# A change to a kernel

A Trainium2 kernel in raw Bass. Each change is traced through the code before it is run; then its result is given, and at the end why.

## The inputs

The reference program's inputs, by name, type and shape:

~~~text
x: float32 [8, 128, 512]
ctx_4096: float32 [8, 128, 512]
L0_ffn_weight: float32 [512, 512]
L0_ffn_bias: float32 [512]
L1_xattn_Wq: float32 [512, 4096]
L1_xattn_bq: float32 [4096]
L1_xattn_Wkv: float32 [512, 2048]
L1_xattn_bkv: float32 [2048]
L1_xattn_Wo: float32 [4096, 512]
L1_xattn_bo: float32 [512]
L1_ffn_W_base: float32 [512, 512]
L1_ffn_b_base: float32 [512]
L1_ffn_W_gate: float32 [8, 512]
L1_ffn_W_thr: float32 [512]
L1_ffn_b_thr: float32 [1]
L1_ffn_A_w: float32 [8, 16, 512]
L1_ffn_B_w: float32 [8, 512, 16]
L2_xattn_Wt: float32 [128, 128]
L2_xattn_Wp: float32 [128, 128]
L2_xattn_Wg: float32 [128, 128]
L2_xattn_Wz: float32 [128, 16]
L2_xattn_gn_w: float32 [128]
L2_xattn_gn_b: float32 [128]
L2_ffn_up: float32 [16, 32, 128]
L2_ffn_down: float32 [16, 128, 32]
L2_ffn_perm: int32 [512]
L3_xattn_Wq: float32 [4096, 512]
L3_xattn_Wk: float32 [1024, 512]
L3_xattn_Wv: float32 [1024, 512]
L3_xattn_Wd: float32 [512, 4096]
L3_ffn_w1: float32 [1376, 512]
L3_ffn_w2: float32 [1376, 512]
L3_ffn_w3: float32 [512, 1376]
~~~

## The kernel

This version passes the check below. Parts that the changes do not touch are left out, as marked.

~~~python
from collections import namedtuple
from contextlib import ExitStack
import numpy as np
import concourse.bass as bass
from concourse import mybir
ALU = mybir.AluOpType
ACT = mybir.ActivationFunctionType
AX = mybir.AxisListType
F32, F32R, I32 = mybir.dt.float32, mybir.dt.float32r, mybir.dt.int32
P = 128
D = 512
K_CH = D // P
N_BATCH = 8
# ... lines 14 to 19 left out
class Steps:
    def __init__(self, sem, names):
        self.sem, self.names, self.at = sem, list(names), 0
    def done(self, instruction, name):
        assert self.names[self.at % len(self.names)] == name, (self.names[self.at % len(self.names)], name)
        self.at += 1
        instruction.then_inc(self.sem, 1)
    def value(self, name, k):
        return k * len(self.names) + (self.names.index(name) + 1)
def both(stage, *more):
    return [(s, j) for j in (0, 1) for s in (stage, *more)]
def hi_lo(t, *index):
    return [t[(slice(None), a) + index] for a in (0, 1)]
def product(pe, out, lhs, rhs, first=True, last=True):
    terms = [(a, b) for l, r in zip(lhs, rhs) for n, a in enumerate(l) for m, b in enumerate(r) if n + m < 2]
    for t, (a, b) in enumerate(terms):
        i = pe.matmul(out, a, b, start=first and t == 0, stop=last and t == len(terms) - 1)
    return i
# ... lines 38 to 51 left out
        self.var, self.rstd, self.tmp = (sb(name + x, [P, 2]) for x in ("_var", "_rstd", "_tmp"))
# ... lines 53 to 100 left out
def sign_shift(bound):
# ... lines 102 to 104 left out
    for i in range(1, 4096):
        s = f(1 + i / 1024)
        low, high = f(s * b), f(s * above)
# ... lines 108 to 113 left out
def wide(t):
# ... lines 115 to 125 left out
class SignedTiles:
# ... lines 127 to 129 left out
    def __init__(self, nc, stack, held, name, codes, first, total):
        self.src, self.dst = codes
        self.first, self.total = first, total
        sb = lambda n, shape, dt=F32: stack.enter_context(nc.sbuf_tensor(name + n, shape, dt))
        sem = lambda n: held.enter_context(nc.semaphore(name + n))
# ... lines 135 to 139 left out
        self.s_in, self.s_scaled, self.s_sign, self.s_step, self.s_coded, self.s_out = (
            sem(n) for n in ("in", "scaled", "sign", "step", "coded", "out"))
# ... lines 142 to 184 left out
class SharedTiles:
    PER = 2
    UNITS = 8
    SIGNS = 14
    def __init__(self, nc, stack, held, name, codes, first, total):
        self.src, self.dst = codes
        self.first, self.total = first, total
        sb = lambda n, shape: stack.enter_context(nc.sbuf_tensor(name + n, shape, F32))
        sem = lambda n: held.enter_context(nc.semaphore(name + n))
# ... lines 194 to 198 left out
        self.s_in, self.s_scaled, self.s_sign, self.s_step, self.s_coded, self.s_out = (
            sem(n) for n in ("in", "scaled", "sign", "step", "coded", "out"))
# ... lines 201 to 243 left out
QUAD = 4
class QuadNorm:
    def __init__(self, sb, name):
        self.stats = sb(name + "_stats", [P, QUAD, 6])
        self.mv = sb(name + "_mean_var", [P, QUAD, 2])
        self.var, self.rstd, self.tmp = (sb(name + x, [P, QUAD]) for x in ("_var", "_rstd", "_tmp"))
    def rates(self, dve, xs):
        for j in range(QUAD):
            dve.bn_stats(self.stats[:, j], xs[j])
        dve.drain()
        self.rates_of_stats(dve)
    def rates_of_stats(self, dve):
        for j in range(QUAD):
            dve.bn_aggr(self.mv[:, j], self.stats[:, j])
        dve.drain()
        dve.tensor_scalar(self.var[:], self.mv[:, :, 1], EPS, None, ALU.add)
        dve.drain()
        inverse_root(dve, self.rstd[:], self.var[:], self.tmp[:])
    def apply(self, dve, out, x, j):
        return dve.tensor_scalar(out, x, self.mv[:, j, 0:1], self.rstd[:, j:j + 1], ALU.subtract, ALU.mult)
# ... lines 264 to 268 left out
        at = next(threads[t], None)
# ... lines 270 to 275 left out
    for at in thread:
        yield time + at
Programs = namedtuple("Programs", "sync gpsimd tensor scalar vector")
def correlation_and_quantized_ffn(nc, held, resid, xnT, w):
    NAMES = ["qa", "qb", "va", "vb", "voa", "vob", "woa", "wob", "icorr", "ieven", "iodd"]
    SPEC = ("va", "vb", "voa", "vob")
    LATER, PITCH = 15.0, 30.0
    PAD = 1500
    START = {"cs": (0.0, PITCH), "spec": (8.0, PITCH), "xs": (9.0, PITCH), "spec2": (11.5, PITCH), "rates1": (0.0, 0), "q": (15.0, PITCH),
# ... lines 285 to 288 left out
    PREPARED = {"dft": -4.0, "w8max": 16.6, "w8row": 16.7, "w8all": 16.8, "w8": 16.9}
    Q = range(QUAD)
    B = range(N_BATCH)
    def at(b, name):
        start, pitch = START[name]
        return start + pitch * (b % QUAD) + LATER * (b // QUAD)
    with ExitStack() as stack:
        sb = lambda name, shape, dt=F32: stack.enter_context(nc.sbuf_tensor("a_" + name, shape, dt))
        sem = lambda name: held.enter_context(nc.semaphore("a_" + name))
        two = lambda name, shape, dt=F32: [sb(f"{name}{t}", shape, dt) for t in (0, 1)]
        xn, xs = two("xn", [P, 2, D]), two("xs", [P, 2, 2, D], F32R)
        w8 = sb("w8", [P, K_CH, D], F32R)
        bias8, ident = sb("bias8", [P, D]), sb("ident", [P, P])
        norm = [QuadNorm(sb, f"norm{t}") for t in (0, 1)]
# ... lines 303 to 314 left out
        neg, wsum, wrec = sb("neg", [P, N_BATCH, 4]), sb("wsum", [P, 4]), sb("wrec", [P, N_BATCH, 4])
        top8, next8, ninth = sb("top8", [P, 4, 8]), sb("next8", [P, 4, 8]), sb("ninth", [P, 4, 8])
        cut, cut2 = sb("cut", [P, 4, P + 8]), sb("cut2", [P, 4, P + 8])
        ctx_in, cs = [ctx_in0, sb("ctx_in1", [P, 2, D])], [cs0, sb("cs1", [P, 2, 2, D], F32R)]
# ... lines 319 to 325 left out
        bank = lambda b, n: ps[:, QUAD * (b // QUAD) + n]
# ... lines 327 to 335 left out
        chunk = lambda c: slice(c * P, (c + 1) * P)
        s_ident, s_dft_in, s_w8_in, s_bias = sem("ident"), sem("dft_in"), sem("w8_in"), sem("bias")
# ... lines 338 to 346 left out
        dve_s = Steps(sem("dve"), ordered(q="prod", top="neg mask", wT="wT", we="we", wo="wo", x1="x1", xT="xT", x2="x2", xnT="xnT"))
        pool_s = Steps(sem("pool"), ordered(cs="cs", xs="xs", prod="psum plow", even="even", wesum="we welow", wosum="wo wolow", xT="x1b"))
        steps = {"pe": pe_s, "act": act_s, "dve": dve_s, "pool": pool_s}
        def waits(eng, b, *names):
            for who, name in names:
                s = steps[who]
                eng.wait_ge(s.sem, s.value((name, b), 0))
# ... lines 354 to 383 left out
                done(pool.tensor_tensor(halves(cs, b)[1], slot(ctx_in, b), halves(cs, b)[0], ALU.subtract), "cs")
                yield at(b, "xs")
                waits(pool, b, ("act", "xs"))
                done(pool.tensor_tensor(halves(xs, b)[1], slot(xn, b), halves(xs, b)[0], ALU.subtract), "xs")
# ... lines 388 to 403 left out
                    done(pool.tensor_tensor(wprod(b, part)[1], t[:, 0], wprod(b, part)[0], ALU.subtract), n + "low")
# ... lines 405 to 410 left out
        def tensor(pe):
# ... lines 412 to 418 left out
            def chain(b):
                done = lambda i, name: pe_s.done(i, (name, b))
                first, j = b // QUAD * QUAD, b % QUAD
                def turn(out, src, *wanted):
                    waits(pe, b, *wanted)
                    for c in range(4):
                        i = pe.transpose(out[:, chunk(c)], src(c), ident[:])
                    return i
# ... lines 427 to 548 left out
        def vector(dve):
# ... lines 550 to 574 left out
            def quad(t):
                n = norm[t]
                def rates():
# ... lines 578 to 591 left out
            def chain(b):
# ... lines 593 to 635 left out
                waits(dve, b, ("pe", "out"), ("act", "xn1"))
# ... lines 637 to 644 left out
                done(dve.scalar_tensor_tensor(x(b), bank(b, 2 + b % 2), w8_scale[:], x(b), ALU.mult, ALU.add), "x2")
# ... lines 646 to 651 left out
        def ready(eng, n):
            waits(eng, QUAD - 1 if n == 0 else N_BATCH - 1, ("dve", "xnT") if n == 3 else ("pe", "out"))
            if n == 2:
                waits(eng, QUAD - 1, ("dve", "xnT"))
    return Programs(sync, gpsimd, tensor, scalar, vector), ready
def grouped_attention(nc, held, T, READ, PITCH, LOWS, tag, resid, xnT, ctxT_dram, w, tables, codes, signed, shared, ready):
    rope = tables is not None
    biased = w.get("bq") is not None
    n_groups, n_heads = w["wq"].shape[0], w["wq"].shape[1]
    units = n_groups * N_BATCH
    scale = float(HEAD_DIM) ** -0.5
    HALF = 4
    TILES = 2
    RAW = 3
    WEIGHTS = [("q", 0), ("q", 1), ("q", 2), ("q", 3), ("k", 0), ("v", 0), ("o", 0), ("o", 1), ("o", 2), ("o", 3)]
    PER = len(WEIGHTS)
    with ExitStack() as stack:
        sb = lambda name, shape, dt=F32: stack.enter_context(nc.sbuf_tensor(tag + name, shape, dt))
        ps = lambda name, shape: stack.enter_context(nc.psum_tensor(tag + name, shape, F32))
        sem = lambda name: held.enter_context(nc.semaphore(tag + name))
# ... lines 672 to 674 left out
        if signed:
            st = SignedTiles(nc, stack, held, tag + "st_", codes, *signed)
        pt = SharedTiles(nc, stack, held, tag + "pt_", codes, *shared)
# ... lines 678 to 681 left out
        raw = sb("raw", [P, RAW, D])
        wq = sb("wq", [P, 2, n_heads, K_CH, P], F32R)
        wk = sb("wk", [P, 2, K_CH, P], F32R)
        with nc.sbuf_tensor(tag + "ctx_pad", [P, K_CH, N_BATCH * P], F32), nc.sbuf_tensor(tag + "ctx_raw", [P, K_CH, N_BATCH * P], F32) as ctx_raw:
# ... lines 686 to 697 stand in the diff
        qT = [sb("qT0", [P, 2, n_heads, HALF, P], F32R), qT1]
        kT0, vv0 = sb("kT0", [P, 2, HALF, P], F32R), sb("vv0", [P, 2, HALF, P], F32R)
        kT, vv = [kT0, sb("kT1", [P, 2, HALF, P], F32R)], [vv0, sb("vv1", [P, 2, HALF, P], F32R)]
# ... lines 701 to 706 stand in the diff
        sums = sb("sums", [P, 2, n_heads])
        recip = sb("recip", [P, 2, n_heads])
        ps_job = ps("ps_job", [P, 2, 512])
        ps_s = ps("ps_s", [P, 2, n_heads, P])
# ... lines 711 to 714 left out
        s_const = sem("const")
        s_raw, act_w, s_w = [sem(f"raw{j}") for j in range(RAW)], sem("act_w"), sem("w")
        pe_s, pe_t, pe_q, pe_kv, pe_o, pe_pv = (sem("pe_" + x) for x in ("s", "t", "q", "kv", "o", "pv"))
        act_vt, pe_vt = sem("act_vt"), sem("pe_vt")
        if biased:
            s_xb, s_bk = sem("xb"), sem("bk")
        act_t, act_e, act_q, act_kv, act_o = (sem("act_" + x) for x in ("t", "e", "q", "kv", "o"))
        dve_m, dve_t, dve_n, dve_q, dve_kv, dve_x, dve_o = (
# ... lines 723 to 757 left out
        EARLY = {-4: -20.0, -3: -18.0, -2: -10.0, -1: -5.0}
        def at(c, x):
            return T + 10.0 * c + x if c >= 0 else T + EARLY[c] + 0.2 * x
# ... lines 761 to 770 left out
        def sync(sp):
            def load(n):
# ... lines 773 to 777 left out
                dst = raw[:, n % RAW] if kind == "o" else raw[:, n % RAW].rearrange("p (k d) -> p k d", k=K_CH)
                sp.dma_start(dst, src).then_inc(s_raw[n % RAW], 16)
            def weights():
# ... lines 781 to 814 left out
        def split_lows(eng):
            for kind, n in SPLITS:
                yield split_at(kind, n) + 0.7
                if kind == "w":
                    high, dst, src = weight_parts(n)
# ... lines 820 to 824 left out
        def gpsimd(pool):
# ... lines 826 to 829 left out
            def low(n):
                high, dst, src = weight_parts(n)
# ... lines 832 to 958 left out
        def scalar(act):
# ... lines 960 to 963 left out
            def weight_high(n):
                dst, _, src = weight_parts(n)
# ... lines 966 to 1051 left out
        def vector(dve):
            def low(dst, src, high, bias=None):
# ... lines 1054 to 1069 left out
            for c in range(-HALF, units + 2):
# ... lines 1071 to 1092 left out
                if jobs_at(c) and rope and i > 1:
                    yield at(c, 2.3)
                    if i == 2:
                        dve.wait_ge(act_kv, kv_before(c))
                        low(kT[nhalf][:, 1], roped[:, (rots - 1) % 2], kT[nhalf][:, 0]).then_inc(dve_kv, 1)
                    else:
                        q_low(q_before(c) - 1, qT[nhalf], roped[:, (rots - 1) % 2], 3)
                if q_jobs(c) and rope:
                    yield at(c, 2.8)
                    if c == -HALF:
                        dve.wait_ge(s_const, 16 * n_const)
# ... lines 1104 to 1106 left out
                if valid(c, 0):
# ... lines 1108 to 1110 left out
                    dve.tensor_tensor(prob[:, c % 2], ps_s[:, c % 2], recip[:, c % 2].unsqueeze(2).broadcast_to([P, n_heads, P]),
                                      ALU.mult).then_inc(dve_n, 1)
                yield at(c, 4.2)
                if values_turn_at(c):
                    dve.wait_ge(act_kv, kv_before(c))
                    low(vv[1 - nhalf][:, 1], four(BANK_V), vv[1 - nhalf][:, 0]).then_inc(dve_kv, 1)
# ... lines 1117 to 1121 left out
                if jobs_at(c) and i == 1 and not rope:
                    dve.wait_ge(act_kv, kv_before(c) + 1)
                    low(kT[nhalf][:, 1], four(BANK_K), kT[nhalf][:, 0], k_bias(c)).then_inc(dve_kv, 1)
# ... lines 1125 to 1134 left out
                if valid(c, 2):
# ... lines 1136 to 1139 left out
                    dve.tensor_tensor(x_b, ps_o[:, c % 2], x_b, ALU.add).then_inc(dve_x, 1)
# ... lines 1141 to 1143 left out
                yield at(c, 9.5)
                if valid(c, 1):
                    dve.wait_ge(act_o, c)
# ... lines 1147 to 1157 stand in the diff
    GATES = E + 1
    NL = E * R + GATES + 1
# ... lines 1160 to 1204 stand in the diff
        xp = [xp0, sb("xp1", [P, 2, 4, QUAD * P], F32R)]
        g_sb = [g_sb0, g_sb1]
# ... lines 1207 to 1216 stand in the diff
        flat = lambda v: v if len(v.shape) == 2 else v.rearrange("p k n -> p (k n)")
        sources = {"wg": (wg, small[:, 2], s_small, 11), "wm": (wm, ps[:, 0, 0:P], s_wm, 0), "wp": (wp, small[:, 3], s_small, 11),
                   "wl": (wl, raw[:, 0, 0:low_cols], s_wide, 3), "wB": (wB, raw[:, 0, low_cols:low_cols + D], s_wide, 3),
                   "up": (up, raw[:, 0, low_cols + D:low_cols + D + up_cols], s_wide, 3), "wb": (wb, raw[:, 1], s_wb, 1),
                   "down": (down, raw[:, 2], s_down, 4)}
        def of(*names):
            return [(n, j) for n in names for j in J]
# ... lines 1224 to 1227 left out
                acted += ([("yT", c - 1)] if h % 4 == 3 and c else []) + [("gelu", h)] + ([("acts", h - 1)] if h else [])
        pe_s = [Steps(sem(f"pe{t}"), [(n, j) for j in J for n in ("g", "y")] + of("t1", "low") + [("hT", 0)] + of("ffn", "p")
                      + [("grp", 0)] + of("y2", "t3", "pick") + ups + [("down", 3)] + of("out", "t4")) for t in (0, 1)]
# ... lines 1231 to 1237 stand in the diff
        steps = {"pe": pe_s, "act": act_s, "dve": dve_s, "pool": pool_s}
        def waits(eng, t, *names):
            for who, name, j in names:
                s = steps[who][t]
                eng.wait_ge(s.sem, s.value((name, j), 0))
        def prepared(eng, name):
            eng.wait_ge(s_split, SPLIT.index(name) + 1)
# ... lines 1245 to 1247 left out
        xs = lambda t, a, j: high_low[t][a][:, j]
        four = lambda v: v.rearrange("p (c t) -> p c t", c=4)
        chunk = lambda c: slice(c * P, (c + 1) * P)
# ... lines 1251 to 1258 stand in the diff
                sp.dma_start(small[16 * g:16 * g + 16, 1, 16 * g:16 * g + 16], w["wz"][g]).then_inc(s_small, 16)
# ... lines 1260 to 1284 stand in the diff
                for j in J:
                    yield at(t, "cs", j)
# ... lines 1287 to 1295 stand in the diff
                    yield at(t, "xs", j)
                    waits(pool, t, ("act", "xs", j))
                    done(pool.tensor_tensor(xs(t, 1, j), xn[t][:, j % 2], xs(t, 0, j), ALU.subtract), ("xs", j))
                    done(pool.tensor_tensor(x[t][j], x[t][j], ctx_in[t][:, j], ALU.add), ("xc", j))
                for h in H:
                    yield at(t, "up", h + 1)
                    waits(pool, t, ("act", "acts", h))
# ... lines 1303 to 1333 stand in the diff
                    if j == 0:
                        prepared(pe, "wl")
                    waits(pe, t, ("dve", "t1", j))
                    done(product(pe, bank(t, j)[:, 0:NL], [[xT(t, a, j)[:, c] for a in (0, 1)] for c in range(K_CH)],
                                 [hi_lo(wl, c) for c in range(K_CH)]), ("low", j))
                yield at(t, "hT")
# ... lines 1340 to 1346 stand in the diff
                    if j == 3:
                        waits(pe, t, ("dve", "hT", 0))
                    product(pe, bank(t, (j + 1) % 4), [[xT(t, a, j)[:, c] for a in (0, 1)] for c in range(K_CH)],
                            [hi_lo(wb, c) for c in range(K_CH)], last=False)
                    waits(pe, t, ("dve", "hT", 0))
                    done(product(pe, bank(t, (j + 1) % 4), [hi_lo(hT[t], j)], [hi_lo(wB)], first=False), ("ffn", j))
                for j in J:
                    yield at(t, "p", j)
                    waits(pe, t, ("pool", "xs", j))
                    done(product(pe, bank(t, j), [hi_lo(wp)], [[xs(t, a, j) for a in (0, 1)]]), ("p", j))
                yield at(t, "grp")
                waits(pe, t, ("dve", "row", 0))
                done(pe.matmul(bank(t, 3)[:, 0:3 * QUAD], group_ones[:], row[t][:].rearrange("p b s -> p (b s)"), start=True, stop=True), ("grp", 0))
                for j in J:
                    if j == 3:
                        yield at(t, "y2", j)
                        waits(pe, t, ("dve", "grp", 0))
                    done(product(pe, bank(t, j), [hi_lo(wm)], [hi_lo(cs[t], j)]), ("y2", j))
                yield from turn("t3", "xn3")
                for c in range(4):
                    yield at(t, "pick", c)
                    if c == 0:
                        pe.wait_ge(s_pick, 1)
                        prepared(pe, "down")
                        waits(pe, t, ("dve", "t3", 3))
                    done(product(pe, bank(t, c), [[pick[:, kc, chunk(c)]] for kc in range(K_CH)],
                                 [[high_low[t][a][:, kc] for a in (0, 1)] for kc in range(K_CH)]), ("pick", c))
                def up_one(h):
                    c, r = divmod(h, 4)
                    rows = slice(32 * r, 32 * r + 32)
                    waits(pe, t, ("dve", "pick", c if h >= 3 else h))
# ... lines 1378 to 1380 left out
                def down_one(c):
                    waits(pe, t, ("pool", "acts", 4 * c + 3), ("dve", "yT", c - 1) if c else ("dve", "pick", 3))
# ... lines 1383 to 1391 left out
                for j in J:
# ... lines 1393 to 1395 left out
                    done(product(pe, bank(t, j), [[xT(t, a, j)[:, c] for a in (0, 1)] for c in range(4)], [[pickT[:, c]] for c in range(4)]), ("out", j))
                yield from turn("t4", "xn4")
            yield from in_order(thread(0), thread(1))
        def scalar(act):
# ... lines 1400 to 1405 stand in the diff
            def thread(t):
                done = act_s[t].done
                def turned(name):
# ... lines 1409 to 1412 left out
                for j in J:
                    yield at(t, "cs", j)
                    act.wait_ge(s_ctx[t], 16)
                    done(act.copy(cs[t][:, 0, j], ctx_in[t][:, j]), ("cs", j))
# ... lines 1417 to 1434 stand in the diff
                    waits(act, t, ("dve", "xn2", j))
                    done(act.copy(xs(t, 0, j), xn[t][:, j % 2]), ("xs", j))
                for j in J:
# ... lines 1438 to 1440 left out
                    waits(act, t, ("pe", "y2", j))
                    done(act.activation(bank(t, j), bank(t, j), ACT.Identity, bias=g_b[t][:, j:j + 1], scale=g_a[t][:, j:j + 1]), ("yn", j))
                yield from turned("t3")
                for c in range(4):
                    yield at(t, "pick", c)
                    waits(act, t, ("pe", "pick", c))
                    done(act.copy(xp[t][:, 0, c], bank(t, c)), ("pick", c))
                def gelu(h):
                    waits(act, t, ("pe", "up", h))
# ... lines 1450 to 1452 left out
                def high(h):
                    waits(act, t, ("act", "gelu", h))
                    if h >= 4:
                        waits(act, t, ("pe", "down", h // 4 - 1))
                    done(act.copy(acts[t][:, 0, h % 4], act_f[t][:, h % 4]), ("acts", h))
                def y_high(c):
                    waits(act, t, ("pe", "down", c))
# ... lines 1460 to 1469 left out
                yield at(t, "down", 3)
                y_high(3)
                yield from turned("t4")
# ... lines 1473 to 1480 stand in the diff
                dve.drain()
                for c in range(K_CH):
                    dve.tensor_scalar(pick[:, c], perm_row[:], iota_col[:, c:c + 1], None, ALU.is_equal)
                    i = dve.tensor_scalar(pickT[:, c], iota_row[:], perm_col[:, c:c + 1], None, ALU.is_equal)
                i.then_inc(s_pick, 1)
            def prepare():
                for name in PREPARED:
# ... lines 1488 to 1493 stand in the diff
                    dve.tensor_tensor(flat(dst[:, 1]), src, flat(dst[:, 0]), ALU.subtract).then_inc(s_split, 1)
            def thread(t):
                done = dve_s[t].done
                def apply(name, j):
                    done(norm[t].apply(dve, xn[t][:, j % 2], x[t][j], j), (name, j))
                def low(name, j):
                    waits(dve, t, ("act", name, j))
                    done(dve.tensor_tensor(xT(t, 1, j), four(bank(t, j)), xT(t, 0, j), ALU.subtract), (name, j))
                def turned(made, name, ready):
# ... lines 1503 to 1505 left out
                    for j in J:
                        yield at(t, name, j)
                        if j < 2:
                            waits(dve, t, ("pe", name, j))
# ... lines 1510 to 1525 stand in the diff
                dve.drain()
                dve.tensor_copy(row[t][:, :, 1], ymv[t][:, :, 0])
                dve.tensor_tensor(row[t][:, :, 2], ymv[t][:, :, 0], ymv[t][:, :, 0], ALU.mult)
# ... lines 1529 to 1532 left out
                waits(dve, t, ("pe", "low", 3))
# ... lines 1534 to 1537 left out
                waits(dve, t, ("act", "gates", 0))
# ... lines 1539 to 1555 left out
                dve.reciprocal(wsum[t][:], wsum[t][:])
                dve.drain()
                dve.scalar_tensor_tensor(weights[t][:], weights[t][:], 2.0, wide(wsum[t][:], E), ALU.mult, ALU.mult)
                dve.drain()
                done(dve.tensor_tensor(hw[t].rearrange("p j (e r) -> p j e r", e=E), ps_low[:, :, 0:E * R].rearrange("p j (e r) -> p j e r", e=E),
                                       weights[t][:].unsqueeze(3).broadcast_to([P, QUAD, E, R]), ALU.mult), ("hw", 0))
                yield at(t, "hT")
                waits(dve, t, ("act", "hT", 0))
                done(dve.tensor_tensor(hT[t][:, 1], four(bank(t, 0)), hT[t][:, 0], ALU.subtract), ("hT", 0))
                for j in J:
                    yield at(t, "ffn", j)
                    waits(dve, t, ("pe", "ffn", j), ("pool", "xb", j))
                    done(dve.tensor_tensor(x[t][j], bank(t, (j + 1) % 4), x[t][j], ALU.add), ("x1", j))
# ... lines 1569 to 1573 left out
                for j in (2, 3):
                    yield at(t, "xs", j)
                    waits(dve, t, ("act", "xs", j - 2), ("pool", "xs", j - 2))
# ... lines 1577 to 1582 left out
                done(dve.tensor_copy(gtmp[t][:], row[t][:, :, 0]), ("row", 0))
                yield at(t, "grp")
                waits(dve, t, ("pe", "grp", 0))
                done(dve.tensor_copy(grp[t][:].rearrange("p b s -> p (b s)"), bank(t, 3)[:, 0:3 * QUAD]), ("grp", 0))
# ... lines 1587 to 1609 left out
                    done(dve.tensor_tensor(x[t][j], bank(t, j), x[t][j], ALU.add), ("x2", j))
# ... lines 1611 to 1617 left out
                    done(dve.tensor_tensor(xp[t][:, 1, c], bank(t, c), xp[t][:, 0, c], ALU.subtract), ("pick", c))
# ... lines 1619 to 1635 left out
def swiglu(nc, held, resid, xnT, scratch, ident_dram, out, codes, signed, shared, before):
    w1d, w2d, w3d = scratch
    HID = w1d.shape[0]
    NH = (HID + P - 1) // P
    HALF = 4
    TOK = HALF * P
    rows = [min(P, HID - P * c) for c in range(NH)]
# ... lines 1643 to 1657 left out
    with ExitStack() as stack:
        sb = lambda name, shape, dt=F32: stack.enter_context(nc.sbuf_tensor("e_" + name, shape, dt))
        sem = lambda name: held.enter_context(nc.semaphore("e_" + name))
# ... lines 1661 to 1664 left out
        ident = sb("ident", [P, P])
        norm = [QuadNorm(sb, f"norm{t}") for t in (0, 1)]
        ps = stack.enter_context(nc.psum_tensor("e_ps", [P, 8, 512], F32))
        with ExitStack() as once:
            st = SignedTiles(nc, once, held, "e_st_", codes, *signed)
            pt = SharedTiles(nc, once, held, "e_pt_", codes, *shared)
            xn_ring = once.enter_context(nc.sbuf_tensor("e_xn", [P, HALF, D], F32))
            xn = lambda b: xn_ring[:, b % HALF]
        w3 = sb("w3", [P, 2, NH, D], F32R)
        s_in, s_id, s_turn, s_high, s_low = [sem(f"in{i}") for i in range(SLOTS)], sem("id"), sem("turn"), sem("high"), sem("low")
        s_xn, s_pair, s_silu, s_hid, s_hhigh, s_hlow = (sem(n) for n in ("xn", "pair", "silu", "hid", "hhigh", "hlow"))
        s_down, s_x, s_out = sem("down"), sem("x"), sem("out")
# ... lines 1677 to 1688 left out
            return n if kind == "w" else 2 * NH + n
        def pair(c, half):
            return (2 * c + half) % PAIRS
# ... lines 1692 to 1698 stand in the diff
                if at >= SLOTS:
                    last = ("w", at - SLOTS) if at - SLOTS < 2 * NH else ("rest", at - SLOTS - 2 * NH)
                    sp.wait_ge(s_turn, turn_index[last] + 1)
                if kind == "w":
                    c = n // 2
                    sp.dma_start(nat[0:rows[c], at % SLOTS], (w1d, w2d)[n % 2][c * P:c * P + rows[c], :]).then_inc(s_in[at % SLOTS], 16)
                else:
                    sp.dma_start(nat[:, at % SLOTS].rearrange("p (q h) -> p q h", q=4)[:, :, 0:rows[n]],
                                 w3d.rearrange("(q p) h -> p q h", p=P)[:, :, n * P:n * P + rows[n]]).then_inc(s_in[at % SLOTS], 16)
            def weights():
# ... lines 1709 to 1726 left out
            for b in range(N_BATCH):
                sp.wait_ge(s_x, b + 1)
                sp.dma_start(out[b], resid[:, b]).then_inc(s_out, 16)
            sp.wait_ge(s_out, 16 * N_BATCH)
# ... lines 1731 to 1735 left out
        def tensor(pe):
# ... lines 1737 to 1758 left out
            def gates():
# ... lines 1760 to 1769 left out
            def downs():
                for b in range(N_BATCH):
# ... lines 1772 to 1778 left out
                    product(pe, ps[:, b % (2 * PAIRS)], [[hs[0:rows[c], a, c, half, j * P:(j + 1) * P] for a in (0, 1)] for c in range(NH)],
                            [[w3[0:rows[c], a, c] for a in (0, 1)] for c in range(NH)]).then_inc(s_down, 1)
            yield from in_order(turns(), gates(), downs())
        def scalar(act):
            def turns():
                for t, (at, kind, n) in enumerate(jobs):
# ... lines 1785 to 1788 left out
                    if kind == "rest" and n == 0:
                        act.wait_ge(s_turn, 1 + max(turn_index["x", b] for b in range(N_BATCH)))
                        act.wait_ge(st.s_out, 16 * st.total)
                        act.wait_ge(pt.s_out, 16 * pt.total)
                    dst, src = views(kind, n, 0)
                    act.copy(dst, src).then_inc(s_high, 1)
            def hidden():
                for k, (c, half) in enumerate(order):
# ... lines 1797 to 1804 left out
                    act.copy(hs[0:r, 0, c, half], hid[0:r, k % 2]).then_inc(s_hhigh, 1)
# ... lines 1806 to 1815 left out
            yield from in_order(turns(), hidden(), signed_tiles(), shared_tiles())
        def vector(dve):
            def norms():
# ... lines 1819 to 1825 stand in the diff
                        yield token_at(b) if half else 6.5
                        if half:
                            dve.wait_ge(s_turn, 1 + turn_index["x", j])
                        norm[half].apply(dve, xn(b), resid[:, b], j).then_inc(s_xn, 1)
            def turns():
                for t, (at, kind, n) in enumerate(jobs):
                    yield at
                    dve.wait_ge(s_high, t + 1)
                    dst, src = views(kind, n, 1)
                    dve.tensor_tensor(dst, src, views(kind, n, 0)[0], ALU.subtract).then_inc(s_low, 1)
# ... lines 1836 to 1859 left out
            def results():
                for b in range(N_BATCH):
                    yield REST + 0.9 * NH + DOWN * (b + 1)
                    dve.wait_ge(s_down, b + 1)
                    dve.tensor_tensor(resid[:, b], ps[:, b % (2 * PAIRS)], resid[:, b], ALU.add).then_inc(s_x, 1)
            yield from in_order(norms(), turns(), hidden(), signed_tiles(), shared_tiles(), results())
    return Programs(sync, gpsimd, tensor, scalar, vector)
def four_layers(nc, w, out):
    scratch = nc.dram_tensor("dequantized", w["quantized"].shape, F32, kind="Internal").ap()
# ... lines 1869 to 1876 stand in the diff
        xnT = stack.enter_context(nc.sbuf_tensor("xnT", [P, 2, K_CH, N_BATCH * P], F32R))
        a, a_ready = correlation_and_quantized_ffn(nc, stack, resid, xnT, w["layer0"])
        b, b_over = grouped_attention(nc, stack, B_AT, B_AT - 43.0, 2.0, "gpsimd", "b_", resid, xnT, w["ctxT"], w["gqa1"], None, codes, (0, 13), (13, 8), a_ready)
# ... lines 1880 to 1903 left out
def kernel(**inputs):
    import concourse.bacc as _bacc
    from concourse.bass_utils import run_bass_kernel_spmd as _run
    I = {name: np.asarray(a) for name, a in inputs.items()}
# ... lines 1908 to 1926 left out
    perm = I["L2_ffn_perm"]
# ... lines 1928 to 1957 left out
    pick = lambda *names: {n.rstrip("13"): d[n] for n in names}
# ... lines 1959 to 1967 left out
~~~

## The check

Each version is built for the chip and then run in the instruction-level simulator with its race detector on. The run must end, and the outputs must be finite and agree with the reference within bounds. A version can fail by a data race, a semaphore race, a deadlock, NaN or inf, wrong values, a read of memory that it has not written, or a refusal by the build. The simulator fills memory that was never written with NaN and refuses most reads of bytes that still belong to an earlier tile. The race detector takes semaphore waits and drains, with what follows from them, as order. Queue order serves between TensorE's matmuls and transposes, except in the row-tile case below; on another engine it does not order a compute instruction's write after an earlier compute instruction's read, whatever the distance. It also counts as data races, when nothing orders them, two engines on one PSUM bank and 32-partition quadrant, reads included; two matmuls from different row tiles of one tiling mode into one bank and quadrant; and two Pool instructions in which different Q7 cores both read or both write the same 16 partitions, the cores being counted from each operand's start partition. A wait on an engine's compute instruction covers its earlier compute instructions. Most reads of SBUF or PSUM bytes last written under another tensor's name are refused, padding included.

## Change 1, to the kernel above

~~~diff
--- before.py
+++ after.py
@@ -686,12 +686,8 @@
             pass
         ctxT = sb("ctxT", [P, 2, K_CH, N_BATCH * P], F32R)
         wv = sb("wv", [P, 2, K_CH, P], F32R)
-        ident = sb("ident", [P, P])
-        if biased:
-            bq = sb("bq", [P, n_groups * n_heads])
-            bk = sb("bk", [P, n_groups])
-            bv = sb("bv", [P, n_groups])
         if rope:
+            ident = sb("ident", [P, P])
             cosT = sb("cosT", [P, P])
             sinT = sb("sinT", [P, P])
             mask = sb("mask", [P, P])
@@ -701,6 +697,11 @@
         with nc.sbuf_tensor(tag + "wo_pad", [P, 15, D], F32), nc.sbuf_tensor(tag + "bo", [P, D], F32) as bo:
             pass
         wo = sb("wo", [P, 2, 2, n_heads, D], F32R)
+        if biased:
+            ident = sb("ident", [P, P])
+            bq = sb("bq", [P, n_groups * n_heads])
+            bk = sb("bk", [P, n_groups])
+            bv = sb("bv", [P, n_groups])
         v_cols = sb("v_cols", [P, HALF, P])
         prob = sb("prob", [P, 2, n_heads, P])
         negmax = sb("negmax", [P, 2, n_heads])
@@ -1147,11 +1148,20 @@
                     low(oT[:, 1], ps_v[:], oT[:, 0], v_bias(c)).then_inc(dve_o, 1)
                 if c >= 0 and c % pt.UNITS == 0 and c // pt.UNITS < pt.total:
                     pt.scale(dve, c // pt.UNITS)
-        def over(eng):
-            eng.wait_ge(dve_x, units)
-            eng.wait_ge(pt.s_out, 16 * pt.total)
-            if signed:
-                eng.wait_ge(st.s_out, 16 * st.total)
+        def over(eng, n):
+            if n < 2:
+                eng.wait_ge(s_w, PER * n_groups)
+                eng.wait_ge(dve_q, n_heads * n_groups * 2)
+                eng.wait_ge(dve_kv, n_groups * 4)
+            if n == 1:
+                eng.wait_ge(pe_pv, units - HALF)
+            if n == 2:
+                eng.wait_ge(dve_n, units)
+            if n == 3:
+                eng.wait_ge(dve_x, units)
+                eng.wait_ge(pt.s_out, 16 * pt.total)
+                if signed:
+                    eng.wait_ge(st.s_out, 16 * st.total)
     return Programs(sync, gpsimd, tensor, scalar, vector), over
 def expert_group_and_permuted_ffn(nc, held, T, resid, xnT, w, before):
     E, R = 8, 16
@@ -1160,45 +1170,48 @@
     H2 = 16
     J = range(QUAD)
     H = range(H2)
-    LATER = 52.0
-    START = {"cs": (0, 0.5), "g": (3, 1.5), "t1": (9, 1.0), "low": (13, 1.4), "gates": (19, 0), "hT": (26, 0), "ffn": (27, 3.6),
-             "norm2": (42, 0), "xs": (47, 1.3), "p": (51, 0.9), "grp": (55, 0), "y2": (58, 0.8), "x2": (58.2, 0.8), "norm3": (62, 0),
-             "t3": (67, 1.0), "pick": (71, 2.0), "up": (80, 1.5), "down": (90.5, 6.0), "out": (112, 2.0), "norm4": (121, 0), "t4": (126, 1.0)}
-    PREPARED = {"wg": -2, "wm": -1, "wp": 0, "wl": 6, "wB": 6.5, "up": 7, "tables": 7.5, "wb": 14, "down": 24}
-    SPLIT = [n for n in PREPARED if n != "tables"]
+    LATER = 54.0
+    START = {"cs": (-14, 0.5), "g": (-11, 1.5), "rates": (-6, 0), "t1": (5, 2.2), "low": (13.5, 1.4), "gates": (20, 0), "hT": (27, 0),
+             "ffn": (41, 3.6), "norm2": (56, 0), "xs": (61, 1.3), "p": (65, 0.9), "grp": (69, 0), "y2": (72, 0.8), "x2": (72.2, 0.8),
+             "norm3": (76, 0), "t3": (81, 1.0), "pick": (85, 2.0), "up": (94, 1.5), "down": (104.5, 6.0), "out": (126, 2.0),
+             "norm4": (135, 0), "t4": (140, 1.0)}
+    PREPARED = {"wg": -13, "wm": -12.5, "wp": -12, "thr": -7, "wl": -4, "wB": 38.5, "wb": 38.8, "up": 39.1, "down": 39.4, "tables": 45}
+    EARLY, RAW, OVER = -19.0, -14.5, 37.6
+    SPLIT = [n for n in PREPARED if n not in ("thr", "tables")]
     def at(t, name, j=0):
         start, pitch = START[name]
-        return T + start + pitch * j + LATER * t
+        return T + start + pitch * j + t * (LATER - (8.0 if start > 40 else 0.0))
     with ExitStack() as stack:
         sb = lambda name, shape, dt=F32: stack.enter_context(nc.sbuf_tensor("c_" + name, shape, dt))
         sem = lambda name: held.enter_context(nc.semaphore("c_" + name))
         two = lambda name, shape, dt=F32: [sb(f"{name}{t}", shape, dt) for t in (0, 1)]
+        def vectors(t):
+            of = lambda name, *shape: sb(f"{name}{t}", [P, QUAD, *shape])
+            return (of("gmax", 1), of("den", 2), of("weights", E), of("wsum", 1), of("wzero", 1), of("z", GATES), of("row", 3), of("grp", 3),
+                    of("ystats", 6), of("ymv", 2), of("gvar"), of("grstd"), of("gtmp"), of("g_a"), of("g_b"), QuadNorm(sb, f"norm{t}"),
+                    sb(f"ident{t}", [P, P]))
         xn1 = sb("xn1", [P, 2, D])
         pickT = sb("pickT", [P, K_CH, D], F32R)
-        group_ones, ident = sb("group_ones", [P, P]), sb("ident", [P, P])
-        gn_w, gn_b, thr_b = sb("gn_w", [P, 1]), sb("gn_b", [P, 1]), sb("thr_b", [P, 1])
+        group_ones = sb("group_ones", [P, P])
+        gn_w, gn_b = sb("gn_w", [P, 1]), sb("gn_b", [P, 1])
         bias_b = sb("bias_b", [P, D])
         iota_col, perm_col_i, perm_col = sb("iota_col", [P, K_CH]), sb("perm_col_i", [P, K_CH], I32), sb("perm_col", [P, K_CH])
-        gmax, den, weights, wsum, wzero = (two(n, [P, QUAD, m]) for n, m in
-                                           (("gmax", 1), ("den", 2), ("weights", E), ("wsum", 1), ("wzero", 1)))
-        z = two("z", [P, QUAD, GATES])
-        row, grp = two("row", [P, QUAD, 3]), two("grp", [P, QUAD, 3])
-        ystats, ymv = two("ystats", [P, QUAD, 6]), two("ymv", [P, QUAD, 2])
-        gvar, grstd, gtmp, g_a, g_b = (two(n, [P, QUAD]) for n in ("gvar", "grstd", "gtmp", "g_a", "g_b"))
-        norm = [QuadNorm(sb, f"norm{t}") for t in (0, 1)]
+        vectors1 = vectors(1)
         down = sb("down", [P, 2, H2, P], F32R)
         up = sb("up", [P, 2, 4, P], F32R)
         wB = sb("wB", [P, 2, D], F32R)
         wb = sb("wb", [P, 2, K_CH, D], F32R)
+        vectors0, thr_b = vectors(0), sb("thr_b", [P, 1])
         wl = sb("wl", [P, 2, K_CH, NL], F32R)
         wp, wg, wm = sb("wp", [P, 2, P], F32R), sb("wg", [P, 2, P], F32R), sb("wm", [P, 2, P], F32R)
         cs0, ctx_in0 = sb("cs0", [P, 2, QUAD, D], F32R), sb("ctx_in0", [P, QUAD, D])
         xn = [sb("xn0", [P, 2, D]), xn1]
+        with nc.sbuf_tensor("c_small", [P, 4, P], F32) as small:
+            pass
         g_sb0 = sb("g_sb0", [P, QUAD, D])
         with ExitStack() as once:
             tmp = lambda name, shape, dt=F32: once.enter_context(nc.sbuf_tensor("c_" + name, shape, dt))
             raw = tmp("raw", [P, 3, 2048])
-            small = tmp("small", [P, 4, P])
             iota_row, perm_row_i, perm_row = tmp("iota_row", [P, D]), tmp("perm_row_i", [P, D], I32), tmp("perm_row", [P, D])
         xp0 = sb("xp0", [P, 2, 4, QUAD * P], F32R)
         g_sb1 = sb("g_sb1", [P, QUAD, D])
@@ -1207,10 +1220,11 @@
         pick = sb("pick", [P, K_CH, D], F32R)
         cs, ctx_in = [cs0, sb("cs1", [P, 2, QUAD, D], F32R)], [ctx_in0, sb("ctx_in1", [P, QUAD, D])]
         acts, act_f = cs, ctx_in
+        gmax, den, weights, wsum, wzero, z, row, grp, ystats, ymv, gvar, grstd, gtmp, g_a, g_b, norm, ident = zip(vectors0, vectors1)
         ps = stack.enter_context(nc.psum_tensor("c_ps", [P, 8, 512], F32))
         hw = [a[:, 0].rearrange("p (j n) -> p j n", j=QUAD) for a in xn]
         hT = [a[:, :, 0].rearrange("p a (j n) -> p a j n", j=QUAD) for a in xp]
-        s_small, s_wide, s_wb, s_down, s_rows, s_const = (sem(n) for n in ("small", "wide", "wb_in", "down_in", "rows", "const"))
+        s_small, s_early, s_wide, s_wb, s_down, s_rows, s_const = (sem(n) for n in ("small", "early", "wide", "wb_in", "down_in", "rows", "const"))
         s_zero, s_wm, s_high, s_split, s_pick = (sem(n) for n in ("zero", "product", "high", "split", "pick"))
         s_ctx = [sem(f"ctx{t}") for t in (0, 1)]
         low_cols, up_cols = K_CH * NL, 4 * P
@@ -1231,7 +1245,7 @@
         act_s = [Steps(sem(f"act{t}"), of("cs", "g", "t1") + [("gates", 0), ("hT", 0)] + of("xs", "yn", "t3", "pick")
                        + acted + [("acts", 15), ("yT", 3)] + of("t4")) for t in (0, 1)]
         turned_order = lambda n, m: [(n, 0), (n, 1), (n, 2), (m, 0), (n, 3), (m, 1), (m, 2), (m, 3)]
-        dve_s = [Steps(sem(f"dve{t}"), [("xn1", 0), ("xn1", 1)] + of("y") + turned_order("xn1", "t1")[2:] + [("z", 0), ("hw", 0), ("hT", 0)]
+        dve_s = [Steps(sem(f"dve{t}"), of("y") + [("xn1", 0), ("xn1", 1)] + turned_order("xn1", "t1")[2:] + [("z", 0), ("hw", 0), ("hT", 0)]
                        + of("x1", "xn2", "p") + [("row", 0), ("grp", 0), ("affine", 0)]
                        + of("x2") + turned_order("xn3", "t3") + of("pick", "yT", "x3") + turned_order("xn4", "t4")) for t in (0, 1)]
         pool_s = [Steps(sem(f"pool{t}"), of("cs", "xb") + [(n, j) for j in J for n in ("xs", "xc")] + [("acts", h) for h in H]) for t in (0, 1)]
@@ -1251,8 +1265,8 @@
         bank = lambda t, n: ps[:, QUAD * t + n]
         banks = lambda t: ps[:, QUAD * t:QUAD * (t + 1)]
         def sync(sp):
-            yield T - 12.0
-            before(sp)
+            yield T + EARLY
+            before(sp, 0)
             sp.dma_start(small[:, 0], w["wt"]).then_inc(s_small, 16)
             sp.wait_ge(s_zero, 1)
             for g in range(8):
@@ -1260,25 +1274,33 @@
             sp.dma_start(small[:, 2], w["wg"]).then_inc(s_small, 16)
             sp.dma_start(small[:, 3], w["wp"]).then_inc(s_small, 16)
             sp.dma_start(ctx_in[0][:], w["ctx"][0:QUAD].rearrange("b p d -> p b d")).then_inc(s_ctx[0], 16)
-            for dst, src in ((ident, w["ident"]), (group_ones, w["group_ones"]), (gn_w, w["gn_w"]), (gn_b, w["gn_b"]),
-                             (thr_b, w["thr_b"].broadcast_to([P, 1])), (bias_b, w["bias_b"].broadcast_to([P, D]))):
-                sp.dma_start(dst[:], src).then_inc(s_const, 16)
+            sp.dma_start(ident[0][:], w["ident"]).then_inc(s_early, 16)
+            sp.dma_start(thr_b[:], w["thr_b"].broadcast_to([P, 1])).then_inc(s_early, 16)
+            yield T + RAW
+            before(sp, 1)
             sp.dma_start(raw[:, 0, 0:low_cols], w["wl"]).then_inc(s_wide, 16)
             sp.dma_start(raw[:, 0, low_cols:low_cols + D], w["wB"]).then_inc(s_wide, 16)
             sp.dma_start(raw[:, 0, low_cols + D:low_cols + D + up_cols], w["up"]).then_inc(s_wide, 16)
             sp.dma_start(raw[:, 1], w["wb"]).then_inc(s_wb, 16)
-            for dst, src in ((iota_row, w["iota"].broadcast_to([P, D])), (iota_col, w["iota_col"]),
-                             (perm_row_i, w["perm"].broadcast_to([P, D])), (perm_col_i, w["perm_col"])):
-                sp.dma_start(dst[:], src).then_inc(s_rows, 16)
             sp.wait_ge(s_zero, 2)
             for r in range(4):
                 sp.dma_start(raw[:, 2].rearrange("p (c r m) -> p c r m", c=4, r=4)[:, :, r, 32 * r:32 * r + 32],
                              w["down"][:, :, r]).then_inc(s_down, 16)
+            yield T + OVER
+            before(sp, 3)
             sp.dma_start(ctx_in[1][:], w["ctx"][QUAD:2 * QUAD].rearrange("b p d -> p b d")).then_inc(s_ctx[1], 16)
+            for dst, src in ((ident[1], w["ident"]), (group_ones, w["group_ones"]), (gn_w, w["gn_w"]), (gn_b, w["gn_b"]),
+                             (bias_b, w["bias_b"].broadcast_to([P, D]))):
+                sp.dma_start(dst[:], src).then_inc(s_const, 16)
+            for dst, src in ((iota_row, w["iota"].broadcast_to([P, D])), (iota_col, w["iota_col"]),
+                             (perm_row_i, w["perm"].broadcast_to([P, D])), (perm_col_i, w["perm_col"])):
+                sp.dma_start(dst[:], src).then_inc(s_rows, 16)
         def gpsimd(pool):
-            yield T - 12.0
-            before(pool)
+            yield T + EARLY
+            before(pool, 0)
             pool.memset(small[:, 1], 0.0).then_inc(s_zero, 1)
+            yield T + RAW
+            before(pool, 1)
             pool.memset(raw[:, 2], 0.0).then_inc(s_zero, 1)
             def thread(t):
                 done = pool_s[t].done
@@ -1287,9 +1309,9 @@
                     waits(pool, t, ("act", "cs", j))
                     done(pool.tensor_tensor(cs[t][:, 1, j], ctx_in[t][:, j], cs[t][:, 0, j], ALU.subtract), ("cs", j))
                 for j in J:
-                    yield at(t, "t1", j)
+                    yield at(t, "ffn") - 0.5
                     if j == 0:
-                        pool.wait_ge(s_const, 16 * 6)
+                        pool.wait_ge(s_const, 16 * 5)
                     waits(pool, t, ("dve", "xn1", j))
                     done(pool.tensor_tensor(x[t][j], x[t][j], bias_b[:], ALU.add), ("xb", j))
                 for j in J:
@@ -1303,31 +1325,39 @@
                     done(pool.tensor_tensor(acts[t][:, 1, h % 4], act_f[t][:, h % 4], acts[t][:, 0, h % 4], ALU.subtract), ("acts", h))
             yield from in_order(thread(0), thread(1))
         def tensor(pe):
-            yield T - 1.5
+            yield T + PREPARED["wm"] - 0.5
+            before(pe, 0)
             pe.wait_ge(s_small, 16 * 11)
             pe.matmul(ps[:, 0, 0:P], small[:, 0], small[:, 1], start=True, stop=True).then_inc(s_wm, 1)
             def thread(t):
                 done = pe_s[t].done
-                def turn(name, made, *before):
+                def turn(name, made, *wanted):
                     for j in J:
                         yield at(t, name, j)
-                        waits(pe, t, ("dve", made, j), *before)
+                        waits(pe, t, ("dve", made, j), *wanted)
+                        if (t, name, j) == (0, "t1", 2):
+                            before(pe, 2)
                         for c in range(4):
-                            i = pe.transpose(bank(t, j)[:, chunk(c)], xn[t][:, j % 2, chunk(c)], ident[:])
+                            i = pe.transpose(bank(t, j)[:, chunk(c)], xn[t][:, j % 2, chunk(c)], ident[t][:])
                         done(i, (name, j))
                 for j in J:
                     yield at(t, "g", j)
                     if j == 0:
                         prepared(pe, "wm")
+                        if t:
+                            before(pe, 3)
                     waits(pe, t, ("pool", "cs", j))
-                    if j >= 2:
-                        waits(pe, t, ("act", "g", j - 2))
-                    done(product(pe, bank(t, j % 2), [hi_lo(wg)], [hi_lo(cs[t], j)]), ("g", j))
-                    if j >= 2:
-                        waits(pe, t, ("dve", "y", j - 2))
-                    done(product(pe, bank(t, 2 + j % 2), [hi_lo(wm)], [hi_lo(cs[t], j)]), ("y", j))
+                    if j:
+                        waits(pe, t, ("act", "g", j - 1))
+                    done(product(pe, bank(t, 0), [hi_lo(wg)], [hi_lo(cs[t], j)]), ("g", j))
+                    if j:
+                        waits(pe, t, ("dve", "y", j - 1))
+                    done(product(pe, bank(t, 1), [hi_lo(wm)], [hi_lo(cs[t], j)]), ("y", j))
                 yield at(t, "t1")
-                pe.wait_ge(s_const, 16 * 6)
+                if t == 0:
+                    pe.wait_ge(s_early, 16 * 2)
+                else:
+                    pe.wait_ge(s_const, 16 * 5)
                 yield from turn("t1", "xn1", ("act", "g", 3), ("dve", "y", 3))
                 for j in J:
                     yield at(t, "low", j)
@@ -1340,7 +1370,7 @@
                 prepared(pe, "wb")
                 waits(pe, t, ("dve", "hw", 0))
                 for j in J:
-                    i = pe.transpose(bank(t, 0)[:, chunk(j)], hw[t][:, j], ident[:])
+                    i = pe.transpose(bank(t, 0)[:, chunk(j)], hw[t][:, j], ident[t][:])
                 done(i, ("hT", 0))
                 for j in J:
                     yield at(t, "ffn", j)
@@ -1400,6 +1430,8 @@
             def prepare():
                 for name in SPLIT:
                     yield T + PREPARED[name]
+                    if name == "wB":
+                        before(act, 3)
                     dst, src, came, n = sources[name]
                     act.wait_ge(came, 16 * n if n else 1)
                     act.copy(flat(dst[:, 0]), src).then_inc(s_high, 1)
@@ -1417,18 +1449,16 @@
                 for j in J:
                     yield at(t, "g", j)
                     waits(act, t, ("pe", "g", j))
-                    if t == 1 and j == 0:
-                        prepared(act, "down")
-                    done(act.copy(g_sb[t][:, j], bank(t, j % 2)), ("g", j))
+                    if j == 0:
+                        prepared(act, "down" if t else "wp")
+                    done(act.copy(g_sb[t][:, j], bank(t, 0)), ("g", j))
                 yield from turned("t1")
                 yield at(t, "gates")
                 waits(act, t, ("dve", "z", 0))
                 done(act.activation(z[t][:], z[t][:], ACT.Exp), ("gates", 0))
                 yield at(t, "hT")
                 waits(act, t, ("pe", "hT", 0))
-                if t == 0:
-                    act.wait_ge(s_pick, 1)
-                prepared(act, "down" if t else "wp")
+                prepared(act, "wb")
                 done(act.copy(hT[t][:, 0], four(bank(t, 0))), ("hT", 0))
                 for j in J:
                     yield at(t, "xs", j)
@@ -1473,8 +1503,6 @@
             yield from in_order(prepare(), thread(0), thread(1))
         def vector(dve):
             def tables():
-                dve.wait_ge(s_const, 16 * 6)
-                dve.tensor_scalar(thr_b[:], thr_b[:], -1.0, None, ALU.mult)
                 dve.wait_ge(s_rows, 16 * 4)
                 dve.tensor_copy(perm_row[:], perm_row_i[:])
                 dve.tensor_copy(perm_col[:], perm_col_i[:])
@@ -1488,6 +1516,10 @@
                     yield T + PREPARED[name] + 0.1
                     if name == "tables":
                         tables()
+                        continue
+                    if name == "thr":
+                        dve.wait_ge(s_early, 16 * 2)
+                        dve.tensor_scalar(thr_b[:], thr_b[:], -1.0, None, ALU.mult)
                         continue
                     dst, src, _, _ = sources[name]
                     dve.wait_ge(s_high, SPLIT.index(name) + 1)
@@ -1510,16 +1542,16 @@
                             apply(made, j + 2)
                         low(name, j)
                 wide = lambda v, n: v.broadcast_to([P, QUAD, n])
-                yield at(t, "cs") - 6
-                if t == 0:
-                    before(dve)
+                for j in J:
+                    yield at(t, "g", j)
+                    waits(dve, t, ("pe", "y", j))
+                    done(dve.bn_stats(ystats[t][:, j], bank(t, 1)), ("y", j))
+                yield at(t, "rates")
+                if t:
+                    before(dve, 3)
                 norm[t].rates(dve, x[t])
                 for j in (0, 1):
                     apply("xn1", j)
-                for j in J:
-                    yield at(t, "g", j)
-                    waits(dve, t, ("pe", "y", j))
-                    done(dve.bn_stats(ystats[t][:, j], bank(t, 2 + j % 2)), ("y", j))
                 yield from turned("xn1", "t1", 2)
                 for j in J:
                     dve.bn_aggr(ymv[t][:, j], ystats[t][:, j])
@@ -1692,7 +1724,7 @@
         order = [(c, half) for c in range(NH) for half in (0, 1)]
         def sync(sp):
             yield 0
-            before(sp)
+            before(sp, 3)
             sp.dma_start(ident[:], ident_dram).then_inc(s_id, 16)
             def load(kind, n):
                 at = loaded(kind, n)
@@ -1819,7 +1851,7 @@
                 for half in (0, 1):
                     yield 0 if half == 0 else 8.0
                     if half == 0:
-                        before(dve)
+                        before(dve, 3)
                     norm[half].rates(dve, [resid[:, HALF * half + j] for j in range(HALF)])
                     for j in range(HALF):
                         b = HALF * half + j
@@ -1869,8 +1901,8 @@
     codes = (w["quantized"], scratch)
     w3 = scratch[2 * HIDDEN:3 * HIDDEN].rearrange("a b -> (a b)").rearrange("(d h) -> d h", d=D)
     B_AT = 186.0
-    C_AT = B_AT + 672.0
-    D_AT = C_AT + 193.0
+    C_AT = B_AT + 625.0
+    D_AT = C_AT + 202.0
     E_AT = D_AT + 662.0
     with ExitStack() as stack:
         resid = stack.enter_context(nc.sbuf_tensor("resid", [P, N_BATCH, D], F32))
~~~

### Trace

1. Hunks in order.
- Attention buffers: `ident` moves under `if rope:`, and otherwise comes with `bq`, `bk`, `bv` after `wo`.
- `over(eng, n)` becomes staged: n 0 waits `s_w`, `dve_q`, `dve_kv`; 1 adds `pe_pv`; 2 waits `dve_n`; 3 is the old full wait without `n`.
- Expert phase constants: `LATER`, `START`, `PREPARED`, `SPLIT` and the slopes of `at` are rewritten. `EARLY`, `RAW`, `OVER` are new.
- Allocation: per-thread vectors and `ident{t}` via `vectors(t)`; `small` now shares its start with `g_sb0`.
- New semaphore `s_early`. `dve_s` order puts `y` ahead of `xn1`.
- sync: loads split into three stages; gpsimd: memsets split into two.
- PE: g only on bank 0, y only on bank 1, new `before` calls, `ident[t]`.
- ACT: `before(act, 3)` at "wB", g waits `prepared(act, "down" if t else "wp")`, hT waits `prepared(act, "wb")`.
- DVE: `thr` entry, y ahead of rates, `before(dve, 3)` only for t=1.
- swiglu passes 3. `C_AT` and `D_AT` move.

2. `ident` placement. Is it defined once in each attention call? The b call has tables `None`, so `rope` is False and `ident` comes only if `biased`. A call with both rope and bias would name it twice. The weight dictionaries are in left-out lines, so the printed lines do not decide it; nothing here is charged as a fault.

3. Staged `over`. Per group, the DVE raises `dve_kv` for k and v of two halves, 4, matching `n_groups * 4`. `dve_q` is `n_heads * 2` per group. At n 0 all q, k and v projections have ended, so `ps_job` (two banks, the first PSUM tensor printed) has been read for the last time. Thread 0's new g and y products use banks 0 and 1 only, and t1 with j=2 waits `before(pe, 2)`, that is `dve_n`, before touching bank 2, where `ps_s` starts. This part is coherent.

4. `small` under `g_sb0`: can g j=0 overwrite inputs not yet split? ACT does `prepared(act, "wp")` at t=0, so `s_split >= 3`. The DVE has then finished the lows of wg, wm and wp, and wm's low came after the PE product of `small[:, 0]` and `small[:, 1]`. Every reader has ended; `prepared(act, "down" if t else "wp")` closes it.

5. g/y bank turnover. j=1: PE waits ACT g 0 before rewriting bank 0 and DVE y 0 before bank 1. j=3 waits g 2 and y 2. ACT reads bank 0 and DVE bank 1 only. The DVE's y step comes before rates, and its `dve_s` list matches: `of("y")`, xn1 0, xn1 1, then the rest. The `done` assertion holds.

6. Now the issue order against the prepared waits. `SPLIT` is the `PREPARED` order without thr and tables: wg, wm, wp, wl, wB, wb, up, down. So `prepared(x, "wl")` means `s_split >= 4` and `prepared(x, "wb")` means `s_split >= 6`.
ACT's `prepare()` yields `T + PREPARED[name]`: -13, -12.5, -12, -4, then 38.5 (wB), 38.8 (wb), 39.1, 39.4.
Thread 0 of ACT yields cs at -14 onward, g at -11 to -6.5, t1 at 5 to 11.6, gates at 20, hT at 27, then xs at 61.
`in_order(prepare(), thread(0), thread(1))` merges by those times; its body is partly left out, but the yields carry absolute times and `at = next(threads[t], None)` fetches the next one.

7. What happens at low j=0, 13.5? PE does `prepared(pe, "wl")`, 4. ACT copied wl at -4 and the DVE subtracted it at -3.9, both ahead of their t1 work. The raw load for wl starts at -14.5. This goes through.

8. What happens at hT, t=0, 27? PE runs `prepared(pe, "wb")`, so it blocks until `s_split` is 6. At that point only wg, wm, wp and wl have been split, so `s_split` is 4. Increments 5 and 6 come from the DVE line `flat(dst[:, 1]), src, flat(dst[:, 0]), ALU.subtract).then_inc(s_split, 1)`, each after `dve.wait_ge(s_high, SPLIT.index(name) + 1)`. For wB that is `s_high >= 5`, raised only by ACT's wB copy.

9. Can ACT reach the wB copy? Its stream has hT (27) ahead of wB (38.5). At hT ACT does `waits(act, t, ("pe", "hT", 0))`, which needs PE's transposes, which stand behind PE's own `s_split >= 6`. The added `prepared(act, "wb")` then asks for the same 6. ScalarE is in-order (the Trainium skill's PSUM page calls its queue strict FIFO), so the wB copy cannot pass the blocked wait.
The DVE is alike: its hT step at 27 waits `("act", "hT", 0)` and stands ahead of its wB low at 38.6.

10. Could another path raise `s_split`? Only the DVE's prepare increments it in printed lines. Thread 1 starts later (cs at -14 + 54 = 40) and does not touch it. The old times had wB 6.5, up 7 and wb 14, all before the old hT at 26, so the wait was then met; the new times put wB and wb after hT at 27 while PE's wait stayed. The cycle is PE hT → DVE wb low → ACT wb copy → ACT hT → PE hT.

11. Does the merge possibly run prepare first? If it ran prepare entirely ahead, ACT's `before(act, 3)` at wB would precede g of t=0, defeating the times; time order is what every other yield relies on.

12. Remaining places. `before(act, 3)` stands after hT, so it is not reached. DVE rates for t=0 lost its `before`; `x[0]` was last written by the DVE's own `x_b` adds, and the DVE waits that come between stand partly in left-out lines, so a race there is only possible. `pool.wait_ge(s_const, 16 * 5)` matches five const loads and `s_early` two. Swiglu's `before(sp, 3)` and `before(dve, 3)` fit the new signature.

13. Weighing: the wait cycle at hT of thread 0 is met on every schedule, since queue order on ACT and DVE is fixed. A race before it is only possible from unseen lines. The forecast is that the expert phase stops at hT, with PE, ACT and DVE waiting on each other.

Verdict before the run: it deadlocks (chance of passing: 5 in 100).

### Result

The version failed with a data race.

~~~text
RaceCondition: Single-core race (core 0)
READ(resid) without proper synchronization with prior op WRITE(resid) which is DVE instruction #1184, but this READ is only synchronized with DVE instructions through #1183.
Prior Instruction I-19528 : DVE TensorTensor wait:S[b_pe_o]>=60 out=[dt.float32@resid_set+1536:[[4096, 128], [1, 512]]] in=[dt.float32@b_ps_o_set+512:[[1024, 128], [1, 512]], dt.float32@resid_set+1536:[[4096, 128], [1, 512]]] op=AluOpType.add  update:S[b_dve_x]++1
Current Instruction I-19536 : DVE BNStats out=[dt.float32@c_norm0_stats_set+18:[[24, 128], [1, 6]]] in=[dt.float32@resid_set+1536:[[4096, 128], [1, 512]]] 
~~~

## Trying a fix

The read is I-19536, `bn_stats` with j = 3 (stats offset 18) of `norm[0].rates`; it takes `resid` at +1536, batch 3. I-19528, DVE #1184, wrote those bytes: the attention's `x_b` add, raising `b_dve_x`. The read is ordered only through #1183. Both sit on the DVE, whose queue order does not count. The removed `if t == 0: before(dve)` waited `dve_x`; step 12 called the resulting race only possible. A repair must order that add before the rates. `before(dve, 3)` or stage 2 would wait for DVE instructions queued later, so a drain fits.

Steps 8 to 10 also hold: hT at 27 precedes wB and wb at 38.5 and 38.8, while PE and ACT wait there for `s_split` 6. hT must follow 38.9, and exceed 40 for its second thread to precede ffn.

~~~diff
--- before.py
+++ after.py
@@ -1172,5 +1172,5 @@
     H = range(H2)
     LATER = 54.0
-    START = {"cs": (-14, 0.5), "g": (-11, 1.5), "rates": (-6, 0), "t1": (5, 2.2), "low": (13.5, 1.4), "gates": (20, 0), "hT": (27, 0),
+    START = {"cs": (-14, 0.5), "g": (-11, 1.5), "rates": (-6, 0), "t1": (5, 2.2), "low": (13.5, 1.4), "gates": (20, 0), "hT": (40.5, 0),
              "ffn": (41, 3.6), "norm2": (56, 0), "xs": (61, 1.3), "p": (65, 0.9), "grp": (69, 0), "y2": (72, 0.8), "x2": (72.2, 0.8),
              "norm3": (76, 0), "t3": (81, 1.0), "pick": (85, 2.0), "up": (94, 1.5), "down": (104.5, 6.0), "out": (126, 2.0),
@@ -1550,4 +1550,6 @@
                 if t:
                     before(dve, 3)
+                else:
+                    dve.drain()
                 norm[t].rates(dve, x[t])
                 for j in (0, 1):
~~~

The drain completes every earlier DVE add before the rates read `resid`. With hT at 40.5, ACT and DVE issue the wB and wb splits first, so `s_split` can reach 6; the second thread gets 40.5 + 46 = 86.5, just before ffn at 87. No semaphore count or allocation changes. The remaining risk is another hidden race where the early tensors overlap live attention buffers, whose layout rests partly on left-out lines. Chance of passing: 66 in 100.

The patched version passed the check.

The run confirms that `dve.drain()` cures the race for the check; the version was not run on a chip. Moving hT was not run alone, so the wait cycle it removes is not proven by a run. PE's `prepared(pe, "wb")` could move to ffn, but for thread 0 the DVE's low at hT would still have to follow the wb split: `xp0` takes the bytes of `raw`, and `hT[0][:, 1]`, which that low writes, lies over the start of `raw[:, 1]`, from which wb is split, so something such as `prepared(act, "wb")` here has to order that write after the split. Given up is thread 0's place for hT at 27, ahead of `OVER`.

## Why change 1 failed

The deciding rule is the checker's, shown by the message: on the DVE a read after a write needs a wait or a drain, and queue order does not serve. Before the change, `eng.wait_ge(dve_x, units)` inside `before` protected the rates.

The Trainium skill's VectorE page agrees that a DVE read after a DVE write without a semaphore can be stale, but one intervening DVE op removed it when measured. The `bn_stats` of j = 0, 1 and 2 intervene here.

On a chip. Only the checker objects to this; by the code and the pages no harm to the result on a chip follows (not run).

The trace in hindsight. Step 12 saw the place and dropped it: "DVE rates for t=0 lost its `before`", then "a race there is only possible". It left the order to waits in left-out lines. The printed stage 0, which thread 0's PE calls before its products, has no `dve_x` wait, and stage 2 comes only at "t1" j=2, after the rates. Step 13 then ranked the race below the deadlock, although `rates` at -6 comes before `hT` at 27.

The cycle of steps 8 to 10 follows from the printed lines if `in_order`, whose body is partly left out, merges by time; the run stopped before it.

To carry over. When a wholesale wait on an earlier phase is split into stages or removed for one thread, list each first read or write of a shared buffer such as `resid` and find the wait or drain that covers the earlier accesses it conflicts with, even when both sides are DVE.
